# A change to a kernel

A Trainium2 kernel in raw Bass for eight cores. Each change is traced through the code before it is run; then its result is given, and at the end why.

## The inputs

From the reference program:

~~~python
kernel_name = 'mk_prb_d1_jaxref_1024_5eecd3'
~~~

The reference program's inputs, by name, type and shape, before any split over the cores:

~~~text
L0_attn_x: float32 [1, 16384, 1024]
L0_attn_Wk: float32 [1024, 1024]
L0_attn_bk: float32 [1024]
L0_attn_Wv: float32 [1024, 1024]
L0_attn_bv: float32 [1024]
L0_attn_Wq: float32 [1024, 1024]
L0_attn_bq: float32 [1024]
L0_attn_Wkp: float32 [1024, 1024]
L0_attn_bkp: float32 [1024]
L0_attn_Wqp: float32 [1024, 1024]
L0_attn_bqp: float32 [1024]
L0_attn_phase_scale: float32 [1024]
L0_attn_ln_g: float32 [1024]
L0_attn_ln_b: float32 [1024]
L0_attn_Wo: float32 [1024, 1024]
L0_attn_bo: float32 [1024]
L0_ffn_k0: bool [2048, 4096]
L0_ffn_k1: bool [4096, 4096]
L0_ffn_k2: bool [4096, 1024]
L0_ffn_s0: float32 []
L0_ffn_s1: float32 []
L0_ffn_s2: float32 []
~~~

## The kernel

This version passes the check below.

~~~python
import math
import numpy as np
import concourse.bass as bass
import concourse.mybir as mybir
from concourse.bass_utils import run_bass_kernel_spmd
F32 = mybir.dt.float32
F16 = mybir.dt.float16
BF16 = mybir.dt.bfloat16
FP8 = mybir.dt.float8e4
U8 = mybir.dt.uint8
I16 = mybir.dt.int16
I32 = mybir.dt.int32
AF = mybir.ActivationFunctionType
ALU = mybir.AluOpType
DT_SZ = {F32: 4, F16: 2, BF16: 2, FP8: 1, U8: 1, I16: 2, I32: 4}
NCORE = 8
S, D = 16384, 1024
TOK = S // NCORE
NG = TOK // 128
NT = 4
NU = 32
GT = 1024
DF = 4096
EPS = 1e-5
TURN = 6.283185
PM1 = 0xB8B8B8B8 - (1 << 32)
H2_SCALE = 1.0 / 256.0
SBUF_BASE = 16512
SBUF_TOP = 229344
def unit(u):
    return u // 16, u % 16 // 2, u // 16 * 2 + u % 2
UNIT_XT = {7 + i: 8 + i for i in range(8)}
U_BIAS, U_SUM = 17, 21
def wo_order():
    yield "s1", 0, 0
    for t in range(NT):
        for c in range(8):
            if t == 0 and c == 3:
                yield "s2", 0, 0
            if t + 1 < NT and c == 4:
                yield "s1", t + 1, 0
            if t + 1 < NT and c == 6:
                yield "s2", t + 1, 0
            yield "o", t, c
def bank_uses():
    uses, fills, before = {}, [0] * 8, [None] * 8
    def use(key, *banks):
        s = banks[0]
        fills[s] += 1
        old = {}
        for b in banks:
            if before[b] is not None:
                old[before[b][0]] = max(before[b][1], old.get(before[b][0], 0))
            before[b] = (s, fills[s])
        uses[key] = (banks, s, fills[s], sorted(old.items()))
    for h in range(2):
        for dc in range(8):
            use(("fuse", "k", h, dc), dc)
    use(("bias", "k"), 0)
    for g in range(4):
        use(("xt", g), 4 + g)
    for h in range(2):
        for dc in range(8):
            use(("fuse", "q", h, dc), dc)
    use(("bias", "q"), 0)
    for g in range(4, 8):
        use(("xt", g), g)
    for u in range(NU):
        if u in UNIT_XT:
            use(("xt", UNIT_XT[u]), 4 + u % 2)
        if u == U_BIAS:
            use(("wobias",), 4 + u % 2)
        use(("k", u), u % 2)
        use(("q", u), 2 + u % 2)
        use(("v", u), 4 + u % 2)
        if u == U_SUM:
            use(("wosum",), 6, 7)
        use(("l0", 0, u), 6, 7)
    n = 0
    for what, t, c in wo_order():
        if what == "o":
            use(("o", t, c), n % 6)
            n += 1
        else:
            use((what, t), 6 if what == "s1" else 7)
    n = 0
    for gr in range(2):
        if gr:
            for m in range(32):
                use(("l0", gr, m), 2 * (n % 4), 2 * (n % 4) + 1)
                n += 1
        for m in range(32):
            use(("l1", gr, m), 2 * (n % 4), 2 * (n % 4) + 1)
            n += 1
        for m in range(8):
            use(("l2", gr, m), 2 * (n % 4), 2 * (n % 4) + 1)
            n += 1
    return uses
def build():
    nc = bass.Bass("TRN2", target_bir_lowering=False)
    def din(name, shape, dtype):
        return nc.dram_tensor(name, list(shape), dtype, kind="ExternalInput").ap()
    x_fm = din("x_fm", [D, TOK], F32)
    x_tm = din("x_tm", [TOK, D], F32)
    wT_in = {"k": din("wkT", [128, 8192], F32), "q": din("wqT", [128, 8192], F32)}
    wp_in = {"k": din("w_kp", [128, 8192], F32), "q": din("w_qp", [128, 8192], F32)}
    wv_in = din("w_v", [8, 128, 1024], F32)
    wo_in = din("w_o", [128, 8192], F32)
    k0t_d = din("k0t", [32, 128, 1024], U8)
    k0b_d = din("k0b", [32, 128, 1024], U8)
    k1_d = din("k1t", [32, 128, 4096], U8)
    k2_d = din("k2t", [8, 128, 4096], U8)
    cols_d = din("cols_c", [128, 64], F32)
    bkq_d = din("bkq_c", [128, 24], F32)
    ident_d = din("ident_c", [128, 128], F32)
    out_d = nc.dram_tensor("out_fm", [D, TOK], F32, kind="ExternalOutput").ap()
    acc_d = nc.dram_tensor("acc_d", [D, TOK], F32, kind="Internal").ap()
    x_fm_v = x_fm.rearrange("(c p) t -> p c t", p=128)
    acc_v = acc_d.rearrange("(c p) t -> p c t", p=128)
    def sb(name, shape, dtype, off):
        per = int(np.prod(shape[1:])) * DT_SZ[dtype]
        assert off % 32 == 0 and SBUF_BASE + off + per <= SBUF_TOP, (name, off, per)
        return nc.alloc_sbuf_tensor_at(name, list(shape), dtype, offset=SBUF_BASE + off)
    O_XN, O_KQ, O_RET, O_H1, O_MISC = 0, 32768, 65536, 98304, 163840
    xn = sb("xn_sb", [128, 2, 8, GT], F16, O_XN)
    kq = sb("kq_sb", [128, 8, 2, 8, 128], BF16, O_KQ)
    ret = sb("ret_sb", [128, 2, 8, GT], BF16, O_RET)
    h1 = sb("h1_sb", [128, 32, GT], F16, O_H1)
    wT = {"k": sb("wkT_sb", [128, 8, 1024], BF16, O_H1), "q": sb("wqT_sb", [128, 8, 1024], BF16, O_H1 + 32768)}
    wp = {"k": sb("wkp_sb", [128, 8, 1024], BF16, O_H1 + 16384), "q": sb("wqp_sb", [128, 8, 1024], BF16, O_H1 + 49152)}
    O_TMP = O_MISC + 3776 + 256 + 4096 + 6144 + 3072
    xt = [sb(f"xt{g}", [128, 1024], F32, O_RET + 4096 * g if g < 7 else O_TMP + 26624 if g == 7
             else O_H1 + 32768 + 4096 * (g - 8)) for g in range(NG)]
    xntm = [sb(f"xntm{i}", [128, 1024], F16, O_RET + 28672 + 2048 * i) for i in range(2)]
    o = O_MISC
    ident = sb("ident_sb", [128, 128], F32, o)
    ident16 = sb("ident16_sb", [128, 128], F16, o + 512)
    ones = sb("ones_sb", [128, 128], BF16, o + 768)
    mask = sb("mask_sb", [128, 1024], BF16, o + 1024)
    cols = sb("cols_sb", [128, 64], F32, o + 3072)
    bkq16 = sb("bkq16_sb", [128, 24], BF16, o + 3328)
    tcols = sb("tcols_sb", [128, 96], F32, o + 3392)
    o += 3392 + 384
    stats = sb("stats_sb", [128, 2, 6], F32, o)
    mv = sb("mv_sb", [128, NG, 2], F32, o + 64)
    rstd = sb("rstd_sb", [128, NG], F32, o + 192)
    o += 256
    O_WV = o
    wv = [sb(f"wv{i}", [128, 8, 128], BF16, o + 2048 * i) for i in range(2)]
    o += 4096
    k0r = [sb(f"k0r{i}", [128, 2, 1024], U8, o + 2048 * i) for i in range(3)]
    o += 6144
    w0 = [sb(f"w0_{i}", [128, 8, 128], FP8, o + 1024 * i) for i in range(3)]
    o += 3072
    assert o == O_TMP
    th = [sb(f"th{i}", [128, 2, 512], F32, o + 4096 * i) for i in range(2)]
    o += 8192
    n16 = sb("n16", [128, 2, 512], I16, o)
    o += 2048
    cs = [sb(f"cs{i}", [128, 2, 2, 512], F16, o + 4096 * i) for i in range(2)]
    o += 8192
    vb = [sb(f"vb{i}", [128, 512], BF16, o + 1024 * i) for i in range(2)]
    o += 2048
    bnd = sb("bnd", [128, 2, 512], BF16, o)
    o += 2048
    mem = [sb(f"mem{i}", [128, 2, 512], F32, o + 4096 * i) for i in range(2)]
    o += 8192
    wo = sb("wo_sb", [128, 8, 1024], BF16, O_KQ)
    wor = sb("wo_raw", [128, 8, 1024], BF16, O_H1 + 49152)
    wsum = sb("wsum_sb", [128, 1024], F32, O_RET + 28672)
    ob = [sb(f"ob{i}", [128, 4, 512], F32, O_KQ + 16384 + 8192 * i) for i in range(2)]
    rsq = [sb(f"rsq{i}", [128, 8, 512], BF16, (O_KQ + 16384, O_TMP + 14336)[i]) for i in range(2)]
    mean2 = sb("mean2", [128, 512], F32, O_TMP)
    var2 = sb("var2", [128, 512], F32, O_TMP + 2048)
    rs2 = [sb(f"rs2_{i}", [128, 512], F32, O_TMP + 10240 + 2048 * i) for i in range(2)]
    po = [sb(f"po{i}", [128, 512], F32, O_TMP + 22528 + 2048 * i) for i in range(3)]
    h2 = sb("h2_sb", [128, 32, GT], F16, O_KQ)
    NKR = 6
    kr = [sb(f"kr{i}", [128, 32, 128], U8, O_TMP + (4096, 16384, 0, 8192, 12288, 20480)[i]) for i in range(NKR)]
    accb = [sb(f"accb{i}", [128, GT], F32, O_XN + 4096 * i) for i in range(4)]
    xr = [sb(f"xr{i}", [128, GT], F32, (O_WV, O_TMP + 24576)[i]) for i in range(2)]
    C = dict(bv=0, bkp=8, bqp=16, psn=24, lng=32, bo=40, s=48, eps=52, eps2=53, hpi=54)
    def col(nm, i=0):
        return cols[:, C[nm] + i:C[nm] + i + 1]
    T = dict(bk=0, bq=8, bwo=16, sg=24, ab=27, fin=30, sgh=31, sg0h=40, tmp=32, lnv=48)
    def tcol(nm, i=0, n=1):
        return tcols[:, T[nm] + i:T[nm] + i + n]
    PSP = [nc.alloc_psum_tensor(f"ps{i}", [128, 1024], F32) for i in range(4)]
    U = bank_uses()
    def bank(key):
        b = U[key][0]
        p = PSP[b[0] // 2]
        if len(b) == 2:
            return p[:]
        return p[:, (b[0] % 2) * 512:(b[0] % 2) * 512 + 512]
    def xn_t(c, t):
        return xn[:, t // 2, c, (t % 2) * 512:(t % 2) * 512 + 512]
    def ret_t(c, t):
        return ret[:, t // 2, c, (t % 2) * 512:(t % 2) * 512 + 512]
    sem = nc.alloc_semaphore
    filled = [sem(f"ps_filled{i}") for i in range(8)]
    drained = [sem(f"ps_drained{i}") for i in range(8)]
    d_cols, d_ident, d_b16 = sem("d_cols"), sem("d_ident"), sem("d_b16")
    d_wT = {w: [sem(f"d_w{w}T{i}") for i in range(4)] for w in "kq"}
    d_wp = {w: [sem(f"d_w{w}p{i}") for i in range(4)] for w in "kq"}
    d_xt = [sem(f"d_xt{g}") for g in range(NG)]
    d_wv = [sem(f"d_wv{i}") for i in range(2)]
    d_k0 = [sem(f"d_k0_{i}") for i in range(3)]
    d_wo = sem("d_wo")
    d_xr = [sem(f"d_xr{i}") for i in range(2)]
    d_acc = [sem(f"d_acc{i}") for i in range(2)]
    d_kr = [sem(f"d_kr{i}") for i in range(NKR)]
    d_ab = [sem(f"d_accb{i}") for i in range(4)]
    d_out = [sem(f"d_out{i}") for i in range(4)]
    r_const, r_scal, r_stat, r_mv = sem("r_const"), sem("r_scal"), sem("r_stat"), sem("r_mv")
    r_lnv, r_rstd, r_xntm = sem("r_lnv"), sem("r_rstd"), sem("r_xntm")
    r_turns, r_red, r_mul = sem("r_turns"), sem("r_red"), sem("r_mul")
    r_sin, r_abs, r_cos = sem("r_sin"), sem("r_abs"), sem("r_cos")
    r_bound, r_scan, r_comb, r_ret = sem("r_bound"), sem("r_scan"), sem("r_comb"), sem("r_ret")
    r_w0, r_diff, r_code = sem("r_w0"), sem("r_diff"), sem("r_code")
    r_wog, r_woc, r_po = sem("r_wog"), sem("r_woc"), sem("r_po")
    r_rsq, r_msq, r_var, r_lnv2, r_rs2 = sem("r_rsq"), sem("r_msq"), sem("r_var"), sem("r_lnv2"), sem("r_rs2")
    r_xres, r_acc = sem("r_xres"), sem("r_acc")
    r_kr = sem("r_kr")
    def take(e, key):
        for s, n in U[key][3]:
            e.wait_ge(drained[s], n)
        return bank(key)
    def full(e, key):
        e.wait_ge(filled[U[key][1]], U[key][2])
    def emptied(e, key):
        e.wait_ge(drained[U[key][1]], U[key][2])
    kr_n = {}
    for gr in range(2):
        for layer, nm in (("l1", 32), ("l2", 8)):
            for m in range(nm):
                kr_n[layer, gr, m] = len(kr_n)
    kr_keys = list(kr_n)
    def pe_prog(e):
        e.wait_ge(r_const, 4)
        def transpose_x(g):
            key = ("xt", g)
            ps = take(e, key).bitcast(F16)
            e.wait_ge(r_xntm, g + 1)
            for c in range(8):
                mm = e.matmul(ps[:, c * 128:c * 128 + 128], lhsT=xntm[g % 2][:, c * 128:c * 128 + 128],
                              rhs=ident16[:], is_transpose=True, start=True, stop=True)
            mm.then_inc(filled[U[key][1]], 1)
        for w in "kq":
            for kf in range(8):
                if kf % 2 == 0:
                    e.wait_ge(d_wT[w][kf // 2], 16)
                    e.wait_ge(d_wp[w][kf // 2], 16)
                for dc in range(8):
                    key = ("fuse", w, 0, dc)
                    ps = take(e, key) if kf == 0 else bank(key)
                    mm = e.matmul(ps, lhsT=wT[w][:, kf, dc * 128:dc * 128 + 128], rhs=wp[w][:, kf, 0:512],
                                  start=(kf == 0), stop=(kf == 7))
                    if kf == 7:
                        mm.then_inc(filled[U[key][1]], 1)
            for dc in range(8):
                key = ("fuse", w, 1, dc)
                ps = take(e, key)
                for kf in range(8):
                    mm = e.matmul(ps, lhsT=wT[w][:, kf, dc * 128:dc * 128 + 128], rhs=wp[w][:, kf, 512:1024],
                                  start=(kf == 0), stop=(kf == 7))
                mm.then_inc(filled[U[key][1]], 1)
            e.wait_ge(d_b16, 16)
            key = ("bias", w)
            ps = take(e, key)
            for c in range(8):
                for kf in range(8):
                    b = bkq16[:, (8 if w == "q" else 0) + kf:(8 if w == "q" else 0) + kf + 1]
                    mm = e.matmul(ps[:, c:c + 1], lhsT=wp[w][:, kf, c * 128:c * 128 + 128], rhs=b,
                                  start=(kf == 0), stop=(kf == 7))
            mm.then_inc(filled[U[key][1]], 1)
            for g in (range(4) if w == "k" else range(4, 8)):
                transpose_x(g)
        def layer0(gr, m):
            n = 32 * gr + m
            e.wait_ge(r_w0, n + 1)
            key = ("l0", gr, m)
            ps = take(e, key)
            for half in range(2):
                for kc in range(8):
                    mm = e.matmul(ps[:, half * 512:half * 512 + 512], lhsT=w0[n % 3][:, kc, :],
                                  rhs=xn_t(kc, 2 * gr + half), start=(kc == 0), stop=(kc == 7))
            mm.then_inc(filled[U[key][1]], 1)
        for dc in range(8):
            emptied(e, ("fuse", "k", 1, dc))
            emptied(e, ("fuse", "q", 1, dc))
        for u in range(NU):
            tp, c, t = unit(u)
            if u % 16 == 0:
                for g in range(8 * tp, 8 * tp + 8):
                    emptied(e, ("xt", g))
            if u in UNIT_XT:
                transpose_x(UNIT_XT[u])
            if u == U_BIAS:
                e.wait_ge(d_wo, 16)
                key = ("wobias",)
                ps = take(e, key)
                for n in range(8):
                    for kc in range(8):
                        mm = e.matmul(ps[:, n:n + 1], lhsT=wor[:, kc, n * 128:n * 128 + 128],
                                      rhs=bkq16[:, 16 + kc:17 + kc], start=(kc == 0), stop=(kc == 7))
                mm.then_inc(filled[U[key][1]], 1)
            for wi, nm in enumerate(("k", "q")):
                key = (nm, u)
                ps = take(e, key)
                for kc in range(8):
                    mm = e.matmul(ps, lhsT=kq[:, c, wi, kc, :], rhs=xn_t(kc, t), start=(kc == 0), stop=(kc == 7))
                mm.then_inc(filled[U[key][1]], 1)
            nv = u // 2
            e.wait_ge(d_wv[nv % 2], 16 * (nv // 2 + 1))
            key = ("v", u)
            ps = take(e, key)
            for kc in range(8):
                mm = e.matmul(ps, lhsT=wv[nv % 2][:, kc, :], rhs=xn_t(kc, t), start=(kc == 0), stop=(kc == 7))
            mm.then_inc(filled[U[key][1]], 1)
            if u == U_SUM:
                e.wait_ge(r_wog, 8)
                key = ("wosum",)
                ps = take(e, key)
                for h in range(2):
                    for kc in range(8):
                        mm = e.matmul(ps[:, h * 512:h * 512 + 512], lhsT=ones[:], rhs=wor[:, kc, h * 512:h * 512 + 512],
                                      start=(kc == 0), stop=(kc == 7))
                mm.then_inc(filled[U[key][1]], 1)
            layer0(0, u)
        for what, t, c in wo_order():
            key = (what, t, c) if what == "o" else (what, t)
            ps = take(e, key)
            if what == "s1":
                e.wait_ge(r_ret, 16 * (t // 2) + 15 + t % 2)
                for i in range(8):
                    mm = e.matmul(ps, lhsT=ones[:], rhs=ret_t(i, t), start=(i == 0), stop=(i == 7))
            elif what == "s2":
                e.wait_ge(r_rsq, t + 1)
                for i in range(8):
                    mm = e.matmul(ps, lhsT=ones[:], rhs=rsq[min(t, 1)][:, i, :], start=(i == 0), stop=(i == 7))
            else:
                if t == 0 and c == 0:
                    e.wait_ge(r_woc, 8)
                for kc in range(8):
                    mm = e.matmul(ps, lhsT=wo[:, kc, c * 128:c * 128 + 128], rhs=ret_t(kc, t),
                                  start=(kc == 0), stop=(kc == 7))
            mm.then_inc(filled[U[key][1]], 1)
        def layer(name, gr, m, h, below):
            key = (name, gr, m)
            n = kr_n[key]
            e.wait_ge(r_kr, n + 1)
            ps = take(e, key)
            w = kr[n % NKR][:].bitcast(FP8)
            for half in range(2):
                for kc in range(32):
                    if m == 0 and half == 0 and (kc == 0 or kc >= 28):
                        emptied(e, (below, gr, max(kc, 27)))
                    mm = e.matmul(ps[:, half * 512:half * 512 + 512], lhsT=w[:, kc, :],
                                  rhs=h[:, kc, half * 512:half * 512 + 512], start=(kc == 0), stop=(kc == 31))
            mm.then_inc(filled[U[key][1]], 1)
        for gr in range(2):
            if gr:
                for m in range(32):
                    layer0(gr, m)
            for m in range(32):
                layer("l1", gr, m, h1, "l0")
            for m in range(8):
                layer("l2", gr, m, h2, "l1")
    def relu(e, key, out, scale):
        full(e, key)
        e.activation(out, bank(key), AF.Relu, scale=scale).then_inc(drained[U[key][1]], 1)
    def act_prog(e):
        def fuse_evac(w, h):
            for dc in range(0, 8, 2):
                key = ("fuse", w, h, dc)
                full(e, key)
                e.activation(kq[:, 4 * h:4 * h + 4, 0 if w == "k" else 1, dc, :],
                             bank(key).rearrange("p (c n) -> p c n", c=4), AF.Identity).then_inc(drained[U[key][1]], 1)
        def ln_rstd(i, g0, g1):
            e.wait_ge(r_mv, g1)
            e.activation(tcol("lnv", g0, g1 - g0), mv[:, g0:g1, 1], AF.Ln, bias=col("eps")).then_inc(r_lnv, 1)
            e.wait_ge(r_lnv, i + 1)
            e.activation(rstd[:, g0:g1], tcol("lnv", g0, g1 - g0), AF.Exp, scale=-0.5).then_inc(r_rstd, 1)
        def xt_evac(g):
            key = ("xt", g)
            full(e, key)
            e.activation(xn[:, g // 8, :, (g % 8) * 128:(g % 8) * 128 + 128],
                         bank(key).bitcast(F16).rearrange("p (c t) -> p c t", c=8),
                         AF.Identity).then_inc(drained[U[key][1]], 1)
        e.wait_ge(d_cols, 16)
        ln_rstd(0, 0, 4)
        fuse_evac("k", 0)
        fuse_evac("k", 1)
        for g in range(4):
            xt_evac(g)
        ln_rstd(1, 4, 8)
        fuse_evac("q", 0)
        fuse_evac("q", 1)
        for g in range(4, 8):
            xt_evac(g)
        def tanh_kq(u):
            c = unit(u)[1]
            if u >= 2:
                e.wait_ge(r_cos, u - 1)
            for i, nm in enumerate(("k", "q")):
                key = (nm, u)
                full(e, key)
                e.activation(th[u % 2][:, i, :], bank(key), AF.Tanh,
                             bias=tcol("bk" if i == 0 else "bq", c)).then_inc(drained[U[key][1]], 1)
        def v_evac(u):
            c = unit(u)[1]
            key = ("v", u)
            full(e, key)
            if u >= 2:
                e.wait_ge(r_bound, u - 1)
            e.activation(vb[u % 2][:], bank(key), AF.Identity, bias=col("bv", c)).then_inc(drained[U[key][1]], 1)
        def sin_cos(u):
            e.wait_ge(r_red, u + 1)
            if u >= 2:
                e.wait_ge(r_comb, u - 1)
            e.activation(cs[u % 2][:, :, 1, :], th[u % 2][:], AF.Sin, scale=TURN).then_inc(r_sin, 1)
            e.activation(th[u % 2][:], th[u % 2][:], AF.Abs).then_inc(r_abs, 1)
            e.wait_ge(r_abs, u + 1)
            e.activation(cs[u % 2][:, :, 0, :], th[u % 2][:], AF.Sin, scale=-TURN, bias=col("hpi")).then_inc(r_cos, 1)
        def squares(t):
            e.wait_ge(r_ret, NU if t else 15)
            if t == 0:
                full(e, ("q", 27))
            if t >= 2:
                full(e, ("s2", t - 1))
            e.activation(rsq[min(t, 1)][:], ret[:, t // 2, :, (t % 2) * 512:(t % 2) * 512 + 512],
                         AF.Square).then_inc(r_rsq, 1)
        emptied(e, ("bias", "k"))
        emptied(e, ("bias", "q"))
        e.wait_ge(r_scal, 8)
        tanh_kq(0)
        v_evac(0)
        for u in range(NU):
            if u == 4:
                ln_rstd(2, 8, 16)
            if u + 1 in UNIT_XT:
                xt_evac(UNIT_XT[u + 1])
            if u + 1 == U_BIAS:
                key = ("wobias",)
                full(e, key)
                e.activation(tcol("bwo", 0, 8), bank(key)[:, 0:8], AF.Identity).then_inc(drained[U[key][1]], 1)
            if u >= 24:
                e.wait_ge(r_woc, u - 23)
            relu(e, ("l0", 0, u), h1[:, u, :], tcol("sg0h"))
            if u + 1 < NU:
                tanh_kq(u + 1)
            sin_cos(u)
            if u + 1 < NU:
                v_evac(u + 1)
            if u + 1 == U_SUM:
                key = ("wosum",)
                full(e, key)
                e.activation(wsum[:], bank(key), AF.Identity, scale=-1.0 / D).then_inc(drained[U[key][1]], 1)
            if u == 28:
                squares(0)
        def mean_of(t):
            full(e, ("s1", t))
            if t:
                e.wait_ge(r_var, t)
            e.activation(mean2[:], bank(("s1", t)), AF.Identity, scale=1.0 / D).then_inc(drained[U["s1", t][1]], 1)
        mean_of(0)
        for t in range(NT):
            if t + 1 < NT:
                squares(t + 1)
            e.wait_ge(r_var, t + 1)
            e.activation(var2[:], var2[:], AF.Ln, bias=col("eps2")).then_inc(r_lnv2, 1)
            e.wait_ge(r_lnv2, t + 1)
            if t >= 2:
                e.wait_ge(r_acc, 8 * (t - 1))
            e.activation(rs2[t % 2][:], var2[:], AF.Exp, scale=-0.5).then_inc(r_rs2, 1)
            if t + 1 < NT:
                mean_of(t + 1)
        for gr in range(2):
            if gr:
                for m in range(32):
                    relu(e, ("l0", gr, m), h1[:, m, :], tcol("sg0h"))
            for m in range(32):
                if gr == 0 and m == 0:
                    e.wait_ge(d_acc[0], 64)
                    e.wait_ge(d_acc[1], 64)
                relu(e, ("l1", gr, m), h2[:, m, :], tcol("sgh"))
            for m in range(8):
                n = 8 * gr + m
                emptied(e, ("l2", gr, m))
                e.dma_start(out_d[m * 128:m * 128 + 128, gr * GT:gr * GT + GT], accb[n % 4][:]).then_inc(d_out[n % 4], 16)
        for i in range(4):
            e.wait_ge(d_out[i], 64)
    def dve_prog(e):
        e.memset(ones[:], 1.0).then_inc(r_const, 1)
        e.memset(mask[:], 1.0).then_inc(r_const, 1)
        e.wait_ge(r_const, 2)
        e.memset(mask[:].rearrange("p (a b) -> p a b", b=64)[:, :, 0:1], 0.0).then_inc(r_const, 1)
        e.wait_ge(d_ident, 16)
        e.tensor_copy(ident16[:], ident[:]).then_inc(r_const, 1)
        def fuse_evac(w, h):
            for dc in range(1, 8, 2):
                key = ("fuse", w, h, dc)
                full(e, key)
                e.tensor_copy(kq[:, 4 * h:4 * h + 4, 0 if w == "k" else 1, dc, :],
                              bank(key).rearrange("p (c n) -> p c n", c=4)).then_inc(drained[U[key][1]], 1)
        def ln_stats(g):
            e.wait_ge(d_xt[g], 16)
            if g:
                e.wait_ge(r_mv, g)
            e.bn_stats(stats[:, 0, :], xt[g][:, 0:512]).then_inc(r_stat, 1)
            e.bn_stats(stats[:, 1, :], xt[g][:, 512:1024]).then_inc(r_stat, 1)
            e.wait_ge(r_stat, 2 * g + 2)
            e.bn_aggr(mv[:, g, :], stats[:]).then_inc(r_mv, 1)
        def ln_norm(g):
            e.wait_ge(r_rstd, g // 4 + 1 if g < 8 else 3)
            if g >= 2:
                full(e, ("xt", g - 2))
            e.tensor_scalar(xntm[g % 2][:], xt[g][:], mv[:, g, 0:1], rstd[:, g:g + 1],
                            op0=ALU.subtract, op1=ALU.mult).then_inc(r_xntm, 1)
        def bias_add(w):
            key = ("bias", w)
            full(e, key)
            e.tensor_tensor(tcol("b" + w, 0, 8), bank(key)[:, 0:8], cols[:, C["b" + w + "p"]:C["b" + w + "p"] + 8],
                            op=ALU.add).then_inc(drained[U[key][1]], 1)
        for g in range(4):
            ln_stats(g)
        e.wait_ge(d_cols, 16)
        s = cols[:, C["s"]:C["s"] + 3]
        psn = cols[:, C["psn"]:C["psn"] + 8]
        e.tensor_scalar(psn, psn, 1.0 / (2.0 * math.pi), None, op0=ALU.mult).then_inc(r_scal, 1)
        e.tensor_scalar(tcol("tmp", 0, 3), s, 0.0, None, op0=ALU.is_gt).then_inc(r_scal, 1)
        e.tensor_scalar(tcol("tmp", 3, 3), s, 0.0, None, op0=ALU.is_lt).then_inc(r_scal, 1)
        e.wait_ge(r_scal, 3)
        e.tensor_tensor(tcol("sg", 0, 3), tcol("tmp", 0, 3), tcol("tmp", 3, 3), op=ALU.subtract).then_inc(r_scal, 1)
        e.wait_ge(r_scal, 4)
        e.tensor_tensor(tcol("ab", 0, 3), tcol("sg", 0, 3), s, op=ALU.mult).then_inc(r_scal, 1)
        e.tensor_scalar(tcol("sgh"), tcol("sg", 1), H2_SCALE, None, op0=ALU.mult).then_inc(r_scal, 1)
        e.tensor_scalar(tcol("sg0h"), tcol("sg", 0), 0.5, None, op0=ALU.mult).then_inc(r_scal, 1)
        e.wait_ge(r_scal, 5)
        e.tensor_tensor(tcol("tmp", 6), tcol("ab", 0), tcol("ab", 1), op=ALU.mult).then_inc(r_mul, 1)
        e.wait_ge(r_mul, 1)
        e.scalar_tensor_tensor(tcol("fin"), tcol("tmp", 6), 8.0 / H2_SCALE, cols[:, C["s"] + 2:C["s"] + 3],
                               op0=ALU.mult, op1=ALU.mult).then_inc(r_scal, 1)
        ln_norm(0)
        ln_norm(1)
        for g in range(4, 8):
            ln_stats(g)
        fuse_evac("k", 0)
        fuse_evac("k", 1)
        bias_add("k")
        for g in range(2, 6):
            ln_norm(g)
        fuse_evac("q", 0)
        fuse_evac("q", 1)
        bias_add("q")
        ln_norm(6)
        ln_norm(7)
        def diff0(n):
            e.wait_ge(d_k0[n % 3], 32 * (n // 3 + 1))
            if n >= 3:
                full(e, ("l0", (n - 3) // 32, (n - 3) % 32))
            w = w0[n % 3][:].rearrange("p k n -> p (k n)").bitcast(I32)
            top, bot = k0r[n % 3][:, 0, :].bitcast(I32), k0r[n % 3][:, 1, :].bitcast(I32)
            e.tensor_tensor(w, top, bot, op=ALU.bitwise_xor).then_inc(r_diff, 1)
            e.wait_ge(r_diff, n + 1)
            e.scalar_tensor_tensor(w, bot, 1, w, op0=ALU.logical_shift_left, op1=ALU.bitwise_or).then_inc(r_code, 1)
            e.wait_ge(r_code, n + 1)
            e.tensor_scalar(w, w, 6, None, op0=ALU.logical_shift_left).then_inc(r_w0, 1)
        def turns(u):
            c = unit(u)[1]
            t = th[u % 2][:]
            emptied(e, ("k", u))
            emptied(e, ("q", u))
            e.tensor_scalar(n16[:], t, col("psn", c), None, op0=ALU.mult).then_inc(r_turns, 1)
            e.wait_ge(r_turns, u + 1)
            e.scalar_tensor_tensor(t, t, col("psn", c), n16[:], op0=ALU.mult, op1=ALU.subtract).then_inc(r_red, 1)
        def memory(u):
            m = mem[u % 2]
            emptied(e, ("v", u))
            e.wait_ge(r_cos, u + 1)
            e.tensor_tensor(bnd[:], vb[u % 2][:, None, :].to_broadcast([128, 2, 512]), cs[u % 2][:, 0, :, :],
                            op=ALU.mult).then_inc(r_bound, 1)
            e.wait_ge(r_bound, u + 1)
            if u >= 2:
                e.wait_ge(r_ret, u - 1)
            e.tensor_tensor_scan(m[:].rearrange("p a t -> p (a t)"), mask[:], bnd[:].rearrange("p a t -> p (a t)"),
                                 0.0, op0=ALU.mult, op1=ALU.add).then_inc(r_scan, 1)
            e.wait_ge(r_scan, u + 1)
            e.tensor_tensor(m[:], m[:], cs[u % 2][:, 1, :, :], op=ALU.mult).then_inc(r_comb, 1)
        for n in range(3):
            diff0(n)
        turns(0)
        for u in range(NU):
            if u < 4:
                ln_stats(8 + 2 * u)
                ln_stats(9 + 2 * u)
            if 5 <= u < 13:
                ln_norm(u + 3)
            if u + 1 < NU:
                turns(u + 1)
            if U_SUM < u < U_SUM + 4:
                emptied(e, ("wosum",))
                full(e, ("q", u + 1))
                for kc in range(3 * (u - U_SUM) - 3, min(3 * (u - U_SUM), 8)):
                    e.tensor_tensor(wo[:, kc, :], wor[:, kc, :], wsum[:], op=ALU.add).then_inc(r_woc, 1)
            memory(u)
            if u + 3 < 32:
                diff0(u + 3)
            if U_BIAS <= u < U_BIAS + 2:
                full(e, ("wobias",))
                for kc in range(4 * (u - U_BIAS), 4 * (u - U_BIAS) + 4):
                    e.tensor_scalar(wor[:, kc, :], wor[:, kc, :], col("lng", kc), None, op0=ALU.mult).then_inc(r_wog, 1)
        for n in range(32, 35):
            diff0(n)
        emptied(e, ("wobias",))
        e.tensor_tensor(tcol("bwo", 0, 8), tcol("bwo", 0, 8), cols[:, C["bo"]:C["bo"] + 8],
                        op=ALU.add).then_inc(r_mul, 1)
        def variance(t):
            emptied(e, ("s1", t))
            if t:
                e.wait_ge(r_rs2, t)
            e.tensor_tensor(var2[:], mean2[:], mean2[:], op=ALU.mult).then_inc(r_msq, 1)
            full(e, ("s2", t))
            e.wait_ge(r_msq, t + 1)
            e.scalar_tensor_tensor(var2[:], bank(("s2", t)), 1.0 / D, var2[:], op0=ALU.mult,
                                   op1=ALU.subtract).then_inc(drained[U["s2", t][1]], 1)
            emptied(e, ("s2", t))
            e.tensor_scalar(var2[:], var2[:], 0.0, None, op0=ALU.max).then_inc(r_var, 1)
        def scaled(n):
            t, c = n // 8, n % 8
            key = ("o", t, c)
            full(e, key)
            if c == 0:
                e.wait_ge(r_rs2, t + 1)
            if n == 2:
                e.wait_ge(r_ret, NU)
            if n >= 3:
                e.wait_ge(r_acc, n - 2)
            e.tensor_tensor(po[n % 3][:], bank(key), rs2[t % 2][:], op=ALU.mult).then_inc(drained[U[key][1]], 1)
        def residual(n):
            t, c = n // 8, n % 8
            h = n // 4
            if n == 0:
                e.wait_ge(r_mul, 2)
            if c % 4 == 0 and h >= 2:
                e.wait_ge(d_acc[h % 2], 16 * (h // 2))
            emptied(e, ("o", t, c))
            e.scalar_tensor_tensor(ob[h % 2][:, c % 4, :], po[n % 3][:], tcol("bwo", c), xn_t(c, t),
                                   op0=ALU.add, op1=ALU.add).then_inc(r_acc, 1)
        def signs(n):
            e.wait_ge(d_kr[n % NKR], 16 * (n // NKR + 1))
            w = kr[n % NKR][:].bitcast(I32)
            e.tensor_scalar(w, w, 7, PM1, op0=ALU.logical_shift_left, op1=ALU.bitwise_xor).then_inc(r_kr, 1)
        variance(0)
        scaled(0)
        for n in range(1, 32):
            scaled(n)
            residual(n - 1)
            if n == 29:
                signs(0)
            if n % 8 == 7 and n < 31:
                variance(n // 8 + 1)
        residual(31)
        def add_out(gr, m):
            n = 8 * gr + m
            key = ("l2", gr, m)
            full(e, key)
            e.wait_ge(r_xres, n + 1)
            e.scalar_tensor_tensor(accb[n % 4][:], bank(key), tcol("fin"), accb[n % 4][:], op0=ALU.mult,
                                   op1=ALU.add).then_inc(drained[U[key][1]], 1)
        for gr in range(2):
            if gr:
                for n in range(35, 64):
                    diff0(n)
            for m in range(0 if gr else 1, 32):
                signs(kr_n["l1", gr, m])
            for m in range(8):
                signs(kr_n["l2", gr, m])
                if m >= 4:
                    add_out(gr, m - 4)
            for m in range(4, 8):
                add_out(gr, m)
    def pool_prog(e):
        def load_v(n):
            if n >= 2:
                full(e, ("v", 2 * n - 3))
            e.dma_start(wv[n % 2][:].rearrange("p k n -> p (k n)"), wv_in[n % 8]).then_inc(d_wv[n % 2], 16)
        for w in "kq":
            for i in range(4):
                cs_ = slice(2048 * i, 2048 * i + 2048)
                e.dma_start(wT[w][:, 2 * i:2 * i + 2, :].rearrange("p k n -> p (k n)"),
                            wT_in[w][:, cs_]).then_inc(d_wT[w][i], 16)
                e.dma_start(wp[w][:, 2 * i:2 * i + 2, :].rearrange("p k n -> p (k n)"),
                            wp_in[w][:, cs_]).then_inc(d_wp[w][i], 16)
            if w == "k":
                e.dma_start(bkq16[:], bkq_d).then_inc(d_b16, 16)
        load_v(0)
        load_v(1)
        for u in range(NU):
            tp, c, t = unit(u)
            if u % 2 == 1 and u // 2 + 2 < 16:
                load_v(u // 2 + 2)
            if u == 12:
                e.wait_ge(r_xntm, 16)
                e.dma_start(wor[:].rearrange("p k n -> p (k n)"), wo_in).then_inc(d_wo, 16)
            e.wait_ge(r_comb, u + 1)
            e.tensor_tensor(ret_t(c, t), mem[u % 2][:, 0, :], mem[u % 2][:, 1, :], op=ALU.add).then_inc(r_ret, 1)
        def add_x(n):
            e.wait_ge(d_ab[n % 4], 16 * (n // 4 + 1))
            e.wait_ge(d_xr[n % 2], 16 * (n // 2 + 1))
            e.tensor_tensor(accb[n % 4][:], accb[n % 4][:], xr[n % 2][:], op=ALU.add).then_inc(r_xres, 1)
        for gr in range(2):
            for m in range(8):
                add_x(8 * gr + m)
    def sp_prog(e):
        e.dma_start(ident[:], ident_d).then_inc(d_ident, 16)
        e.dma_start(cols[:], cols_d).then_inc(d_cols, 16)
        def load_x(g):
            e.dma_start(xt[g][:], x_tm[g * 128:g * 128 + 128, :]).then_inc(d_xt[g], 16)
        def load_k0(n):
            m = n % 32
            if n >= 3:
                e.wait_ge(r_w0, n - 2)
            e.dma_start(k0r[n % 3][:, 0, :], k0t_d[m]).then_inc(d_k0[n % 3], 16)
            e.dma_start(k0r[n % 3][:, 1, :], k0b_d[m]).then_inc(d_k0[n % 3], 16)
        for g in range(8):
            load_x(g)
        for n in range(3):
            load_k0(n)
        full(e, ("bias", "q"))
        for g in range(8, NG):
            load_x(g)
        for n in range(3, 38):
            load_k0(n)
        def store_acc(h):
            e.wait_ge(r_acc, 4 * h + 4)
            c0, t = 4 * (h % 2), h // 2
            e.dma_start(acc_v[:, c0:c0 + 4, t * 512:t * 512 + 512], ob[h % 2][:]).then_inc(d_acc[h % 2], 16)
        def load_kr(key):
            n = kr_n[key]
            if n == 0:
                e.wait_ge(r_ret, NU)
            elif n == 1:
                full(e, ("s2", 3))
            elif n == 2:
                e.wait_ge(r_rs2, NT)
            elif n == 3:
                e.wait_ge(r_acc, 24)
            elif n < NKR:
                e.wait_ge(r_acc, 32)
            else:
                full(e, kr_keys[n - NKR])
            src = k1_d if key[0] == "l1" else k2_d
            e.dma_start(kr[n % NKR][:].rearrange("p k n -> p (k n)"), src[key[2]]).then_inc(d_kr[n % NKR], 16)
        def load_acc(gr, m):
            n = 8 * gr + m
            rows, ts = slice(m * 128, m * 128 + 128), slice(gr * GT, gr * GT + GT)
            if n == 0:
                e.wait_ge(d_acc[0], 64)
                e.wait_ge(d_acc[1], 64)
            if n >= 4:
                e.wait_ge(d_out[n % 4], 16 * (n // 4))
            e.dma_start(accb[n % 4][:], acc_d[rows, ts]).then_inc(d_ab[n % 4], 16)
            if n >= 2:
                e.wait_ge(r_xres, n - 1)
            e.dma_start(xr[n % 2][:], x_fm[rows, ts]).then_inc(d_xr[n % 2], 16)
        for h in range(8):
            store_acc(h)
            for n in {4: (0,), 5: (1,), 6: (2, 3), 7: (4, 5)}.get(h, ()):
                load_kr(kr_keys[n])
        for gr in range(2):
            if gr:
                for n in range(38, 64):
                    load_k0(n)
            for m in range(6 if gr == 0 else 0, 32):
                load_kr(("l1", gr, m))
            for m in range(8):
                load_kr(("l2", gr, m))
                load_acc(gr, m)
    with nc.Block() as block:
        block.tensor(pe_prog)
        block.scalar(act_prog)
        block.vector(dve_prog)
        block.gpsimd(pool_prog)
        block.sync(sp_prog)
    return nc
def _prep_shared(inputs):
    f = np.ascontiguousarray
    def arr(nm):
        return np.asarray(inputs[nm], dtype=np.float32)
    def chunked(v):
        return v.reshape(8, 128).T
    d = {}
    for k, nm in (("kp", "Wkp"), ("qp", "Wqp"), ("o", "Wo")):
        d[f"w_{k}"] = f(arr(f"L0_attn_{nm}").reshape(8, 128, 1024).transpose(1, 0, 2).reshape(128, 8192))
    for k, nm in (("wkT", "Wk"), ("wqT", "Wq")):
        d[k] = f(arr(f"L0_attn_{nm}").T.reshape(8, 128, 1024).transpose(1, 0, 2).reshape(128, 8192))
    d["w_v"] = f(arr("L0_attn_Wv").reshape(8, 128, 8, 128).transpose(2, 1, 0, 3).reshape(8, 128, 1024))
    cols = np.zeros((128, 64), np.float32)
    for i, nm in enumerate(("bv", "bkp", "bqp", "phase_scale", "ln_g", "bo")):
        cols[:, 8 * i:8 * i + 8] = chunked(arr(f"L0_attn_{nm}"))
    for i in range(3):
        cols[:, 48 + i] = arr(f"L0_ffn_s{i}")
    cols[:, 52] = EPS
    cols[:, 53] = EPS * D
    cols[:, 54] = math.pi / 2
    d["cols_c"] = cols
    d["bkq_c"] = f(np.concatenate([chunked(arr(f"L0_attn_{nm}")) for nm in ("bk", "bq", "ln_b")], axis=1))
    k0 = np.asarray(inputs["L0_ffn_k0"]).view(np.uint8)
    for nm, part in (("k0t", k0[:D]), ("k0b", k0[D:])):
        d[nm] = f(part.reshape(8, 128, 32, 128).transpose(2, 1, 0, 3).reshape(32, 128, 1024))
    for nm, key, mo in (("k1t", "L0_ffn_k1", 32), ("k2t", "L0_ffn_k2", 8)):
        k = np.asarray(inputs[key]).view(np.uint8)
        d[nm] = f(k.reshape(32, 128, mo, 128).transpose(2, 1, 0, 3).reshape(mo, 128, 4096))
    d["ident_c"] = np.eye(128, dtype=np.float32)
    return d
def kernel(**inputs):
    nc = build()
    shared = _prep_shared(inputs)
    x = np.asarray(inputs["L0_attn_x"], dtype=np.float32).reshape(S, D)
    in_maps = []
    for c in range(NCORE):
        xs = x[c * TOK:(c + 1) * TOK]
        m = dict(shared)
        m["x_tm"] = np.ascontiguousarray(xs)
        m["x_fm"] = np.ascontiguousarray(xs.T)
        in_maps.append(m)
    res = run_bass_kernel_spmd(nc, in_maps, core_ids=list(range(NCORE)))
    out = np.concatenate([r["out_fm"].T for r in res.results], axis=0)
    return out.reshape(1, S, D).astype(np.float32)
~~~

## The check

Each version is built for the chip and then run in the instruction-level simulator with its race detector on. The run must end, and the outputs must be finite and agree with the reference within bounds. A version can fail by a data race, a semaphore race, a deadlock, NaN or inf, wrong values, a read of memory that it has not written, or a refusal by the build. The simulator fills memory that was never written with NaN and refuses most reads of bytes that still belong to an earlier tile.

## Change 1, to the kernel above

~~~diff
--- before.py
+++ after.py
@@ -31,6 +31,10 @@
     return u // 16, u % 16 // 2, u // 16 * 2 + u % 2
 UNIT_XT = {7 + i: 8 + i for i in range(8)}
 U_BIAS, U_SUM = 17, 21
+NS = 8
+X_FIRST = 6
+UNIT_L0 = {u: NS + 2 * u // 3 for u in range(24) if u % 3}
+UNIT_L0.update({u: u for u in range(24, NU)})
 def wo_order():
     yield "s1", 0, 0
     for t in range(NT):
@@ -53,18 +57,18 @@
                 old[before[b][0]] = max(before[b][1], old.get(before[b][0], 0))
             before[b] = (s, fills[s])
         uses[key] = (banks, s, fills[s], sorted(old.items()))
+    for g in range(8):
+        use(("xt", g), 4 + g % 4)
+    for m in range(NS):
+        use(("l0", 0, m), 2 * (m % 4), 2 * (m % 4) + 1)
     for h in range(2):
         for dc in range(8):
             use(("fuse", "k", h, dc), dc)
     use(("bias", "k"), 0)
-    for g in range(4):
-        use(("xt", g), 4 + g)
     for h in range(2):
         for dc in range(8):
             use(("fuse", "q", h, dc), dc)
     use(("bias", "q"), 0)
-    for g in range(4, 8):
-        use(("xt", g), g)
     for u in range(NU):
         if u in UNIT_XT:
             use(("xt", UNIT_XT[u]), 4 + u % 2)
@@ -75,7 +79,8 @@
         use(("v", u), 4 + u % 2)
         if u == U_SUM:
             use(("wosum",), 6, 7)
-        use(("l0", 0, u), 6, 7)
+        if u in UNIT_L0:
+            use(("l0", 0, UNIT_L0[u]), 6, 7)
     n = 0
     for what, t, c in wo_order():
         if what == "o":
@@ -126,9 +131,9 @@
     kq = sb("kq_sb", [128, 8, 2, 8, 128], BF16, O_KQ)
     ret = sb("ret_sb", [128, 2, 8, GT], BF16, O_RET)
     h1 = sb("h1_sb", [128, 32, GT], F16, O_H1)
-    wT = {"k": sb("wkT_sb", [128, 8, 1024], BF16, O_H1), "q": sb("wqT_sb", [128, 8, 1024], BF16, O_H1 + 32768)}
-    wp = {"k": sb("wkp_sb", [128, 8, 1024], BF16, O_H1 + 16384), "q": sb("wqp_sb", [128, 8, 1024], BF16, O_H1 + 49152)}
     O_TMP = O_MISC + 3776 + 256 + 4096 + 6144 + 3072
+    wT = {"k": sb("wkT_sb", [128, 8, 1024], BF16, O_H1 + 16384), "q": sb("wqT_sb", [128, 8, 1024], BF16, O_H1 + 49152)}
+    wp = {"k": sb("wkp_sb", [128, 8, 1024], BF16, O_H1 + 32768), "q": sb("wqp_sb", [128, 8, 1024], BF16, O_TMP)}
     xt = [sb(f"xt{g}", [128, 1024], F32, O_RET + 4096 * g if g < 7 else O_TMP + 26624 if g == 7
              else O_H1 + 32768 + 4096 * (g - 8)) for g in range(NG)]
     xntm = [sb(f"xntm{i}", [128, 1024], F16, O_RET + 28672 + 2048 * i) for i in range(2)]
@@ -246,6 +251,22 @@
                 mm = e.matmul(ps[:, c * 128:c * 128 + 128], lhsT=xntm[g % 2][:, c * 128:c * 128 + 128],
                               rhs=ident16[:], is_transpose=True, start=True, stop=True)
             mm.then_inc(filled[U[key][1]], 1)
+        def layer0(gr, m):
+            n = 32 * gr + m
+            e.wait_ge(r_w0, n + 1)
+            key = ("l0", gr, m)
+            ps = take(e, key)
+            for half in range(2):
+                for kc in range(8):
+                    mm = e.matmul(ps[:, half * 512:half * 512 + 512], lhsT=w0[n % 3][:, kc, :],
+                                  rhs=xn_t(kc, 2 * gr + half), start=(kc == 0), stop=(kc == 7))
+            mm.then_inc(filled[U[key][1]], 1)
+        for g in range(8):
+            transpose_x(g)
+        for g in range(4, 8):
+            emptied(e, ("xt", g))
+        for m in range(NS):
+            layer0(0, m)
         for w in "kq":
             for kf in range(8):
                 if kf % 2 == 0:
@@ -274,25 +295,13 @@
                     mm = e.matmul(ps[:, c:c + 1], lhsT=wp[w][:, kf, c * 128:c * 128 + 128], rhs=b,
                                   start=(kf == 0), stop=(kf == 7))
             mm.then_inc(filled[U[key][1]], 1)
-            for g in (range(4) if w == "k" else range(4, 8)):
-                transpose_x(g)
-        def layer0(gr, m):
-            n = 32 * gr + m
-            e.wait_ge(r_w0, n + 1)
-            key = ("l0", gr, m)
-            ps = take(e, key)
-            for half in range(2):
-                for kc in range(8):
-                    mm = e.matmul(ps[:, half * 512:half * 512 + 512], lhsT=w0[n % 3][:, kc, :],
-                                  rhs=xn_t(kc, 2 * gr + half), start=(kc == 0), stop=(kc == 7))
-            mm.then_inc(filled[U[key][1]], 1)
         for dc in range(8):
             emptied(e, ("fuse", "k", 1, dc))
             emptied(e, ("fuse", "q", 1, dc))
         for u in range(NU):
             tp, c, t = unit(u)
-            if u % 16 == 0:
-                for g in range(8 * tp, 8 * tp + 8):
+            if u == 16:
+                for g in range(8, NG):
                     emptied(e, ("xt", g))
             if u in UNIT_XT:
                 transpose_x(UNIT_XT[u])
@@ -327,7 +336,8 @@
                         mm = e.matmul(ps[:, h * 512:h * 512 + 512], lhsT=ones[:], rhs=wor[:, kc, h * 512:h * 512 + 512],
                                       start=(kc == 0), stop=(kc == 7))
                 mm.then_inc(filled[U[key][1]], 1)
-            layer0(0, u)
+            if u in UNIT_L0:
+                layer0(0, UNIT_L0[u])
         for what, t, c in wo_order():
             key = (what, t, c) if what == "o" else (what, t)
             ps = take(e, key)
@@ -389,16 +399,16 @@
                          bank(key).bitcast(F16).rearrange("p (c t) -> p c t", c=8),
                          AF.Identity).then_inc(drained[U[key][1]], 1)
         e.wait_ge(d_cols, 16)
-        ln_rstd(0, 0, 4)
-        fuse_evac("k", 0)
-        fuse_evac("k", 1)
-        for g in range(4):
-            xt_evac(g)
-        ln_rstd(1, 4, 8)
-        fuse_evac("q", 0)
-        fuse_evac("q", 1)
-        for g in range(4, 8):
-            xt_evac(g)
+        for i in range(2):
+            ln_rstd(i, 4 * i, 4 * i + 4)
+            for g in range(4 * i, 4 * i + 4):
+                xt_evac(g)
+        e.wait_ge(r_scal, 8)
+        for m in range(NS):
+            relu(e, ("l0", 0, m), h1[:, m, :], tcol("sg0h"))
+        for w in "kq":
+            fuse_evac(w, 0)
+            fuse_evac(w, 1)
         def tanh_kq(u):
             c = unit(u)[1]
             if u >= 2:
@@ -445,9 +455,11 @@
                 key = ("wobias",)
                 full(e, key)
                 e.activation(tcol("bwo", 0, 8), bank(key)[:, 0:8], AF.Identity).then_inc(drained[U[key][1]], 1)
-            if u >= 24:
-                e.wait_ge(r_woc, u - 23)
-            relu(e, ("l0", 0, u), h1[:, u, :], tcol("sg0h"))
+            if u in UNIT_L0:
+                m = UNIT_L0[u]
+                if m >= 24:
+                    e.wait_ge(r_woc, m - 23)
+                relu(e, ("l0", 0, m), h1[:, m, :], tcol("sg0h"))
             if u + 1 < NU:
                 tanh_kq(u + 1)
             sin_cos(u)
@@ -523,8 +535,6 @@
             full(e, key)
             e.tensor_tensor(tcol("b" + w, 0, 8), bank(key)[:, 0:8], cols[:, C["b" + w + "p"]:C["b" + w + "p"] + 8],
                             op=ALU.add).then_inc(drained[U[key][1]], 1)
-        for g in range(4):
-            ln_stats(g)
         e.wait_ge(d_cols, 16)
         s = cols[:, C["s"]:C["s"] + 3]
         psn = cols[:, C["psn"]:C["psn"] + 8]
@@ -542,20 +552,6 @@
         e.wait_ge(r_mul, 1)
         e.scalar_tensor_tensor(tcol("fin"), tcol("tmp", 6), 8.0 / H2_SCALE, cols[:, C["s"] + 2:C["s"] + 3],
                                op0=ALU.mult, op1=ALU.mult).then_inc(r_scal, 1)
-        ln_norm(0)
-        ln_norm(1)
-        for g in range(4, 8):
-            ln_stats(g)
-        fuse_evac("k", 0)
-        fuse_evac("k", 1)
-        bias_add("k")
-        for g in range(2, 6):
-            ln_norm(g)
-        fuse_evac("q", 0)
-        fuse_evac("q", 1)
-        bias_add("q")
-        ln_norm(6)
-        ln_norm(7)
         def diff0(n):
             e.wait_ge(d_k0[n % 3], 32 * (n // 3 + 1))
             if n >= 3:
@@ -567,6 +563,22 @@
             e.scalar_tensor_tensor(w, bot, 1, w, op0=ALU.logical_shift_left, op1=ALU.bitwise_or).then_inc(r_code, 1)
             e.wait_ge(r_code, n + 1)
             e.tensor_scalar(w, w, 6, None, op0=ALU.logical_shift_left).then_inc(r_w0, 1)
+        for g in range(4):
+            ln_stats(g)
+        for n in range(3):
+            diff0(n)
+        for g in range(4):
+            ln_norm(g)
+        for g in range(4, 8):
+            ln_stats(g)
+        for g in range(4, 8):
+            ln_norm(g)
+        for n in range(3, NS):
+            diff0(n)
+        for w in "kq":
+            fuse_evac(w, 0)
+            fuse_evac(w, 1)
+            bias_add(w)
         def turns(u):
             c = unit(u)[1]
             t = th[u % 2][:]
@@ -588,7 +600,7 @@
                                  0.0, op0=ALU.mult, op1=ALU.add).then_inc(r_scan, 1)
             e.wait_ge(r_scan, u + 1)
             e.tensor_tensor(m[:], m[:], cs[u % 2][:, 1, :, :], op=ALU.mult).then_inc(r_comb, 1)
-        for n in range(3):
+        for n in range(NS, NS + 3):
             diff0(n)
         turns(0)
         for u in range(NU):
@@ -605,8 +617,8 @@
                 for kc in range(3 * (u - U_SUM) - 3, min(3 * (u - U_SUM), 8)):
                     e.tensor_tensor(wo[:, kc, :], wor[:, kc, :], wsum[:], op=ALU.add).then_inc(r_woc, 1)
             memory(u)
-            if u + 3 < 32:
-                diff0(u + 3)
+            if u in UNIT_L0 and UNIT_L0[u] + 3 < 32:
+                diff0(UNIT_L0[u] + 3)
             if U_BIAS <= u < U_BIAS + 2:
                 full(e, ("wobias",))
                 for kc in range(4 * (u - U_BIAS), 4 * (u - U_BIAS) + 4):
@@ -686,6 +698,7 @@
             if n >= 2:
                 full(e, ("v", 2 * n - 3))
             e.dma_start(wv[n % 2][:].rearrange("p k n -> p (k n)"), wv_in[n % 8]).then_inc(d_wv[n % 2], 16)
+        e.wait_ge(d_xt[X_FIRST], 16)
         for w in "kq":
             for i in range(4):
                 cs_ = slice(2048 * i, 2048 * i + 2048)
@@ -726,12 +739,15 @@
             e.dma_start(k0r[n % 3][:, 1, :], k0b_d[m]).then_inc(d_k0[n % 3], 16)
         for g in range(8):
             load_x(g)
-        for n in range(3):
+            if g == 3:
+                for n in range(3):
+                    load_k0(n)
+        for n in range(3, NS + 3):
             load_k0(n)
         full(e, ("bias", "q"))
         for g in range(8, NG):
             load_x(g)
-        for n in range(3, 38):
+        for n in range(NS + 3, 38):
             load_k0(n)
         def store_acc(h):
             e.wait_ge(r_acc, 4 * h + 4)
~~~

### Trace

1. Hunks in the diff's order.
 - Constants: `NS`, `X_FIRST`, `UNIT_L0` are new.
 - `bank_uses`: all eight `xt` uses come first on banks 4..7, then `l0` 0..7 on bank pairs; unit `l0` only where `u in UNIT_L0`.
 - SBUF: `wT`/`wp` move; `wp["q"]` goes to `O_TMP`.
 - PE: transposes 0..7, four `emptied`, eight `layer0`, then the fusion; unit loop guarded.
 - ACT: `xt_evac`, `relu` 0..7, then `fuse_evac`; guarded `relu`.
 - DVE: scalars first, then stats, `diff0`, norms, `diff0` 3..7, fusion; `diff0` 8..10; guarded `diff0`.
 - Pool: wait on `d_xt[X_FIRST]`. SP: k0 loads reordered.

2. `UNIT_L0[u] = NS + 2 * u // 3`, which parses as 8 + ((2u)//3). u=1 gives 8, u=2 gives 9, u=4 gives 10, u=5 gives 11, u=13 gives 16, u=14 gives 17, u=16 gives 18, u=20 gives 21, u=22 gives 22, u=23 gives 23, then u=24..31 maps to itself. Keys u%3 in {1,2} below 24 number 16, for 8..23. With 0..7 done early, each m of 0..31 appears once, in rising order.

3. Does PE order match `bank_uses` order? The table has xt 0..7, l0 0..7, k fusion, k bias, q fusion, q bias. PE runs `transpose_x(g)`, `layer0(0, m)`, then `for w in "kq"` with fusion and bias. They agree. In units, xt, wobias, k, q, v, wosum, l0 agree too. At u=21 there is wosum and no l0.

4. Drain counts. Bank 4 gets xt0, xt4, l0(2), l0(6): fills 1..4. Bank 5 gets xt1, xt5 in its own count; the l0 pairs are recorded as (4,3) and (4,4). Fuse k dc=5 therefore waits `drained[4]` at 4 and is fill 3 of bank 5. ACT drains bank 5 twice in `xt_evac` and DVE's `fuse_evac` makes it 3. Bank 0: l0(0), l0(4), fuse k twice, bias k = 5, fuse q twice, bias q = 8. Each increment follows a fill that PE issues only after `take` has seen the previous drain, so ACT and DVE increments on one semaphore are ordered. No ambiguous wait arises.

5. Can l0 write a bank still being read? l0(2) takes banks 4 and 5 with waits (4,2) and (5,2), which are the evacuations of xt4 and xt5. l0(0) uses banks 0 and 1 for the first time. l0(4) waits `drained[0]` at 1, set by relu 0. The bank×quadrant collision rule of the Trainium skill's PSUM page is respected by these waits.

6. Is `xn` complete before the early `layer0`? It reads `xn_t(kc, 0)` and `xn_t(kc, 1)`, tokens of groups 0..7. PE waits `emptied` for xt 4..7, i.e. `drained[4..7]` at 2, which also counts groups 0..3. The removed u=0 wait is covered by the same lines; u=16 keeps 8..15.

7. SBUF overlays from `O_H1` up. Counted from there, h1 row m sits at 2048·m; rows 0..7 use 0..16384. `wT["k"]` is at 16384, `wp["k"]` at 32768, `wT["q"]` at 49152. Early relu writes touch none of the weights. Row 8 is written at u=1, after PE has left the fusion, and ACT sees that through `full`.

8. `xt8..15` load into 32768..65536, over `wp["k"]` and `wT["q"]`. SP waits `full(e, ("bias", "q"))`, the last PE read of either; the TensorE page states that matmuls complete in program order. Safe.

9. Now h1 rows 16..21 are written earlier than before: row 16 at u=13 instead of u=16, over xt8. Is `ln_norm(8)` done? It runs in DVE's u=5; PE transposes xt8 at u=7 after `r_xntm`, and ACT does `xt_evac(8)` at u=6, before relu 16. Row 17 at u=14 is alike. Rows 18..23 cover xt9..11, evacuated by ACT at u=7..9. Rows 24..31 cover `wor` and keep `e.wait_ge(r_woc, m - 23)` with m = u.

10. `wp["q"]` at `O_TMP`..+16384 overlays th (0..8192), n16 (..10240), cs[0] and half of cs[1]; xt7 is at +26624, clear. First writer of th is `tanh_kq(0)`, behind ACT's `emptied(e, ("bias", "q"))`; DVE drains that bank only after the PE's last `wp["q"]` read. n16 is written after `emptied(e, ("k", 0))`, cs by ACT later. Closed by that ACT wait. The end addresses of the new tensors lie below xt7's existing end.

11. Progress at the start. SP issues ident, cols, x0..3, k0 0..2, x4..7 with no waits, so `d_xt[6]` arrives and Pool continues. DVE: scalars need only `d_cols`; stats 0..3; `diff0` 0..2; `ln_norm(0..3)` wait `r_rstd` 1 from ACT, which needs `r_mv` 4. ACT evacuates xt0..3, then `ln_rstd(1)` waits `r_mv` 8 from stats 4..7, which DVE reaches. xt4 waits for `drained[4]` 1. No cycle.

12. `diff0(3)` waits `full` of l0(0); PE needs xt4..7 drained, and `ln_norm(7)` precedes `diff0(3)` on DVE. `diff0(7)` waits l0(4), which needs relu 0; ACT waits `r_scal` 8, incremented early. SP's `load_k0(10)` waits `r_w0` 8, from `diff0(7)`, before DVE's fusion work. `diff0(8..10)` use loads 8..10 already issued, and l0(5..7) need no later DVE work. `load_k0(11)` waits `r_w0` 9, after `bias q`. All reachable.

13. Unit loop: `diff0(UNIT_L0[u] + 3)` waits `full` of l0 `UNIT_L0[u]`, issued by PE in the same u. At u=1 it makes 11, needed at u=5; at u=28 it makes 31; then 32..34. r_w0 counts stay consecutive. `w0[n % 3]` and `k0r[n % 3]` reuse keep their waits.

14. Same-engine neighbours: `ln_norm` after `diff0` touches other bytes; mv reaches DVE through `r_rstd`; psn is covered by `r_scal`; `tcol("sg0h")` is covered on ACT by the new `wait_ge(r_scal, 8)`. In l1, h1 rows 0..7 were drained on banks 0, 2, 4, 6, and PE took those banks again for the fusion after waiting. `xntm` reuse keeps `full(xt, g-2)`.

15. Operands and dtypes are unchanged, so no new legality or numeric question arises. The riskiest new access is the overlay of `wp["q"]` on `th`, closed by `emptied(e, ("bias", "q"))`; next is h1 row 16 over xt8, closed by ACT's own `xt_evac(8)`. No fault was found; the forecast is a pass.

Verdict before the run: it passes the check (chance of passing: 92 in 100).

### Result

The version passed the check. It also gave the right result on a Trainium2 chip.

## Why change 1 passed

A near version deadlocked:

~~~text
DeadlockException: Deadlock detected!
simulate(): machine quiescent with 5 timeline(s) still parked — deadlock:
  Core 0: ACT waits for DVE, DVE waits for ACT.
  Core 0: ACT is stuck at I-8999 (EventSemaphore, just before kernel.py:384): r_woc (Sem196) is 0 and must be >= 1. DVE I-10116 (TensorTensor, kernel.py:620) would add 1, but comes 7 instructions after I-10109, where DVE is stuck; 7 more instructions would add to it.
[cut]
~~~

From that version to this one:

~~~diff
--- before.py
+++ after.py
@@ -34,8 +34,6 @@
 NS = 8
 X_FIRST = 6
-UNIT_L0 = {}
-for _u in range(NU):
-    if (_u + 1) * (32 - NS) // NU > _u * (32 - NS) // NU:
-        UNIT_L0[_u] = NS + _u * (32 - NS) // NU
+UNIT_L0 = {u: NS + 2 * u // 3 for u in range(24) if u % 3}
+UNIT_L0.update({u: u for u in range(24, NU)})
 def wo_order():
     yield "s1", 0, 0
~~~

The fragile place is the order inside one ACT unit. ACT does `e.wait_ge(r_woc, m - 23)` and the relu of row m before `tanh_kq(u + 1)`. DVE does `turns(u + 1)`, with its wait for the drain of `("k", u + 1)`, before the `r_woc` additions of its own unit, the first of which is at u=22.

In the near version `UNIT_L0[22]` was 8 + 22·24//32 = 24. ACT in unit 22 waits for `r_woc` 1 before it runs `tanh_kq(23)`. DVE in unit 22 waits in `turns(23)` for that tanh before its first addition, so each holds the other. The message fits: `r_woc` is 0 and must be 1, and the blocked DVE instruction stands 7 before the TensorTensor. Counted in the code with each wait as one instruction, the seventh before the first addition is the wait on `("k", 23)`.

`UNIT_L0.update({u: u for u in range(24, NU)})` prevents this. Row 24 falls in unit 24, so its tanh of unit 23 and DVE's unit-22 additions (three) come first. Units 24 to 26 need 1 to 3, added at DVE unit 22; units 27 to 29 need 4 to 6, added at 23; units 30 and 31 need 7 and 8, added at 24. The rule comes from the code's own order and the message.

The trace in hindsight. The forecast was right, but the trace did not test the place where the near version broke. Step 9 only notes that rows 24..31 keep the `r_woc` wait with m = u; neither it nor step 13 follows that wait through `turns(u + 1)` and `tanh_kq(u + 1)`. Step 15 ranks the `wp["q"]` overlay as the riskiest access, a sound overlay closed by the ACT wait, while the tightest dependence was `r_woc`. Among the steps that carried the pass are 4, 6, 8, 9, 10, 11 and 12. Their numbers recount correctly: fills, offsets, `r_scal` 8, `r_w0` 8 and 9. One clause of step 8 is false: the `("bias", "q")` matmuls read `wp["q"]`, so they are not the last read of `wp["k"]` or `wT["q"]`. Those last reads are the `("bias", "k")` matmuls and the `("fuse", "q", 1, dc)` matmuls, which PE issues earlier, so SP's wait covers them and the step's conclusion holds. The result settles the overlay and early-progress doubts for the simulator's run, and a chip run gave the right values.

To carry over. When work that waits on a semaphore is moved to an earlier loop trip, check for each such trip which trip of the other engine makes the count, and whether that engine first needs something the waiting engine does later in the same trip.
